# Graph layer with typed edge messages and gated recurrent node update

A Trainium2 kernel in raw Bass, and a series of changes to it. Each change is traced through the code, then its result is given.

Each block of the kernel drives one engine, and semaphores alone order the engines. Vector picks, per 128-edge row and edge type, the edge records in order (`pick_job`) and computes where they go (`row_segment`); Pool writes them to the DRAM table `lists` with indirect DMAs, as a left and a right half per job, in pieces of fixed sizes. Sync waits on `l_listed`, loads list rows unit by unit, and Pool gathers the edge ends; Vector, Scalar and Tensor then normalise, multiply and store the messages, and a later stage combines them per node group and stores the output. `pipeline` runs the first steps with integer indices, then a loop unrolled by 8, then the last steps. `check_inputs` sets `general` for inputs outside the fast path's bounds, and a separate path then computes the sums.

## The inputs

The reference program's inputs, by name, type and shape:

~~~text
x: float32 [100000, 128]
src: int32 [50000]
dst: int32 [50000]
edge_type_4: int32 [50000]
L0_gnn_W1: float32 [4, 256, 128]
L0_gnn_b1: float32 [4, 128]
L0_gnn_W2: float32 [4, 128, 128]
L0_gnn_b2: float32 [4, 128]
L0_gnn_W_ih: float32 [384, 128]
L0_gnn_W_hh: float32 [384, 128]
L0_gnn_b_ih: float32 [384]
L0_gnn_b_hh: float32 [384]
~~~

## The kernel

This version passes the check below. Parts that the changes do not touch are left out, as marked.

~~~python
from contextlib import ExitStack
import concourse.bass as bass
from concourse import mybir
F32 = mybir.dt.float32
F32R = mybir.dt.float32r
I32 = mybir.dt.int32
ALU = mybir.AluOpType
ACT = mybir.ActivationFunctionType
AX_X = mybir.AxisListType.X
P = 128
D = 128
TYPES = 4
TILES = 4
GROUP = TILES * P
HALF = GROUP // 2
WIN = 64
EPS = 1e-5
RSQRT_SEED = 0x5F3759DF
CAP_TILES = 102
CAP = CAP_TILES * P
UNITS = 2 * CAP_TILES
PITCH = 272
ROW = 2 * D + 1
TAG = 2 * D
UNROLL = 8
HEAD = 64
LAG = 20
AHEAD = 7
MARGIN = 5
PIECES = (32, 16, 8)
LONGEST = PIECES[0]
VALUE_BITS = 17
KEY_ONE = 1 << 29
PICK_OPS = 22
SPAN = (1 << 12) - 1
WRITE_FROM = 16
WRITE_EVERY = 4
WRITE_HEAD = 112
LIST_HEAD = 128
LN_COLS = 32
LN_ROOTS = 12
def groups_of(rows):
    return -(-rows // GROUP)
def due(value):
    return not isinstance(value, int) or value > 0
def within(g, count):
    return not isinstance(g, int) or 0 <= g < count
def uses(g, slot, ring, inc):
    return (g - slot) * (inc // ring) + inc
def pipeline(nc, eng, last, loop_end, step, head=HEAD):
    for i in range(0, head):
        step(i, i % UNROLL)
    with nc.Fori(head, loop_end - UNROLL + 1, UNROLL, engines=[eng.engine], hint_back_edge=True) as i:
        for j in range(UNROLL):
            step(i + j, j)
    for i in range(loop_end, last + 1):
        step(i, i % UNROLL)
def gnn_layer(nc, x, edge_rows, dst_cols, dst_flat, types, W1, b1, W2, b2, WihT, WhhT, b_ih, b_hh, out):
    NODES = x.shape[0]
    NG = groups_of(NODES)
    EG = edge_rows.shape[1]
    ECOLS = EG * TILES
    EROWS = ECOLS * P
    SEGMENTS = -(-ECOLS // P)
    BOUNDS = 2 * NG
    BP = BOUNDS // 4
    LAST = NG - 1 + LAG + 2
    LOOP_END = (UNITS - 2) // UNROLL * UNROLL
    JUNK = TYPES * CAP
    WRITES = SEGMENTS * TYPES * 2 * len(PIECES)
    lists = nc.dram_tensor("lists", (JUNK + WRITES * P * LONGEST, 2), I32, kind="Internal").ap()
    DENSE = TYPES * CAP
    MROWS = DENSE + NG * GROUP
    messages = nc.dram_tensor("messages", (MROWS, PITCH), F32, kind="Internal").ap()
    node_sums = nc.dram_tensor("node_sums", (NG * GROUP + P, D), F32, kind="Internal").ap()
    starts_dram = nc.dram_tensor("starts", (P * 16,), I32, kind="Internal").ap()
    ctx = ExitStack()
    with ctx:
        def sb(name, shape, dt=F32):
            return ctx.enter_context(nc.sbuf_tensor(name, shape, dt))
        def sem(name):
            return ctx.enter_context(nc.semaphore(name))
# ... lines 83 to 167 left out
        def borrow(buffer, at, width):
            return buffer.rearrange("p r w -> p (r w)")[:, at:at + width]
# ... lines 170 to 202 left out
        ROW_COLS = 2 * len(PIECES) * TYPES
# ... lines 204 to 239 left out
        bank = [ctx.enter_context(nc.psum_tensor(f"bank{b}", [P, GROUP], F32)) for b in range(8)]
# ... lines 241 to 347 left out
        N_WEIGHTS = 8
        N_SPLITS = 3
        NODE_TILES = NG * TILES
        LN_LAST = max(UNITS, NG - 1 + LAG - 8)
        LN_END = LN_LAST
        GENERAL_STEP = 16
        CHECK_STEP = 14
        block = ctx.enter_context(nc.Block())
        TAIL = NODES - (NG - 1) * GROUP
        parts = [(k, min(P, TAIL - k * P)) for k in range(TILES) if TAIL > k * P]
        def unit_rows(table, q, pair_):
            two = table[2 * pair_ * CAP:2 * (pair_ + 1) * CAP, :].rearrange("(t c) w -> c t w", t=2)
            return two[bass.ds((q - pair_) * (P // 2), P), :, :]
        def segment_of(q):
            return min(SEGMENTS - 1, -(-(q // 2 + 1 + MARGIN) // (P // TILES)) - 1)
        seg_rows = [min(P, ECOLS - k * P) for k in range(SEGMENTS)]
        @block.sync
        def _(sp):
            def load_segment(k):
                rows = slice(0, seg_rows[k])
                flat = slice(k * P * P, k * P * P + seg_rows[k] * P)
                sp.dma_start(type_rows[rows, k, :], types[0, flat].rearrange("(c p) -> c p", p=P)).then_inc(s_rows[k], 16)
                sp.dma_start(ends[rows, k, 1, :], dst_flat[flat].rearrange("(c p) -> c p", p=P)).then_inc(s_rows[k], 16)
# ... lines 371 to 375 left out
            sp.wait_ge(s_spread, 1)
            sp.dma_start(lists[0:TYPES * CAP, :].rearrange("(p c) k -> p (c k)", p=P), spread_rows).then_inc(s_padded, 16)
            sp.dma_start(w1[:], W1.rearrange("t (k p) o -> p t k o", p=P)).then_inc(s_weights, 16)
            sp.dma_start(w2[:], W2.rearrange("t p o -> p t o")).then_inc(s_weights, 16)
            sp.dma_start(wih[:], WihT).then_inc(s_weights, 16)
            sp.dma_start(whh[:], WhhT).then_inc(s_weights, 16)
            sp.dma_start(bih[:], b_ih).then_inc(s_weights, 16)
            sp.dma_start(bhh[:], b_hh).then_inc(s_weights, 16)
            sp.dma_start(b1_cols[:], b1.rearrange("t p -> p t"), allow_slow_non_contiguous=True).then_inc(s_weights, 16)
            sp.dma_start(b2_two[:], b2.rearrange("(a t) o -> a (t o)", a=1).to_broadcast([P, TYPES * D])
                         ).then_inc(s_weights, 16)
            def load_rows(q, m):
                s = m % UNROLL
                sp.dma_start(rows_now[:, s], unit_rows(lists, q, m % 2)).then_inc(l_loaded[s], 16)
            def wait_listed(k, pair_):
                sp.wait_ge(l_listed[k][pair_], 2 * len(PIECES) * 16)
            for q in range(2):
                wait_listed(0, q)
                load_rows(q, q)
            for n in range(2):
                sp.dma_start(pairs[:, n, :], dst_flat[n:n + EROWS].rearrange("(p c) -> p c", p=P)
                             ).then_inc(s_pairs, 16)
            def starts_and_general(i):
                if i == 7:
                    sp.wait_ge(s_starts_i, 1)
                    sp.dma_start(starts_dram.rearrange("(p c) -> p c", p=P), starts_i[:]).then_inc(s_starts_out, 16)
                    sp.wait_ge(s_starts_out, 16)
                    for n in range(2):
                        sp.dma_start(starts_two[:, n, :], starts_dram[4 * n:4 * n + 16 * BP]
                                     .rearrange("(p c) -> p c", p=BP)).then_inc(s_starts_two, 16)
                    sp.dma_start(starts[:], starts_dram[0:4 * BOUNDS].rearrange("(a n) -> a n", a=1)
# ... lines 407 to 428 left out
            def step(i, m):
# ... lines 430 to 437 left out
                if isinstance(i, int) and i == LIST_HEAD - 1:
                    for k in range(segment_of(q) + 1, SEGMENTS):
                        for pair_ in range(2):
                            wait_listed(k, pair_)
                if isinstance(i, int):
                    starts_and_general(i)
# ... lines 444 to 466 left out
            for s in range(4):
                last = (NG - 1 - s) // 4 * 4 + s
                extra = 16 * (len(parts) - 1) if last == NG - 1 else 0
                sp.wait_ge(n_stored[s], uses(last, s, 4, 16) + extra)
        @block.gpsimd
        def _(pool):
            G = nc.gpsimd
            G.iota(iota_i[:], pattern=[[1, HALF]], base=0, channel_multiplier=0)
            G.iota(part_i[:], pattern=[[0, 1]], base=0, channel_multiplier=1)
            G.iota(spread_rows.rearrange("p (a n k) -> p a n k", a=3, k=2), pattern=[[0, 3], [1, TYPES * CAP // P // 3], [0, 2]],
                   base=0, channel_multiplier=0).then_inc(s_spread, 1)
            G.iota(spare_i[:, 0:SEGMENTS * ROW_COLS], pattern=[[P * LONGEST, SEGMENTS * ROW_COLS]], base=JUNK,
                   channel_multiplier=LONGEST)
            G.iota(list_base_i, pattern=[[CAP, TYPES]], base=0, channel_multiplier=0)
            G.iota(base_i[:], pattern=[[HALF, 2 * NG]], base=0, channel_multiplier=0)
            G.iota(bound_i[:], pattern=[[HALF, 4]], base=0, channel_multiplier=4 * HALF)
            G.iota(limit_i[:], pattern=[[0, 16]], base=(AHEAD + 1) // 2 * P, channel_multiplier=P)
            G.iota(bound_line_i, pattern=[[HALF, 4 * P]], base=0, channel_multiplier=0)
            G.memset(three_halves[:], 1.5)
            G.memset(g_power[:], -0.5).then_inc(s_iota, 1)
            def write_half(h):
                job, side = h // 2, h % 2
                k, t = job // TYPES, job % TYPES
                rows = slice(0, seg_rows[k])
                source = (picks_0[rows, t, side, :] if k == 0 else picks[rows, job - TYPES, side, :])
                for z, size in enumerate(PIECES):
                    at = 2 * (LONGEST - size) if side else 0
                    written = l_listed[k][t // 2] if side else l_left[job % 2]
                    G.indirect_dma_start(lists, bass.IndirectOffsetOnAxis(ap=list_rows[rows, k, z, side, t:t + 1], axis=0),
                                         source[:, at:at + 2 * size], None).then_inc(written, 16)
            def wait_half(h):
                job, side = h // 2, h % 2
                pool.wait_ge(s_pick, PICK_OPS * (job + 1))
                pool.wait_ge(s_rowed, 1 if job < TYPES else SEGMENTS)
                if side:
                    pool.wait_ge(l_left[job % 2], (job // 2 + 1) * len(PIECES) * 16)
            def gather(q, m, ends_):
                s = m % UNROLL
                for end in ends_:
                    for t in range(2):
                        G.indirect_dma_start(e_x[:, s, 2 * end + t, :], None, x,
                                             bass.IndirectOffsetOnAxis(ap=rows_now[:, s, t, end:end + 1], axis=0)
                                             ).then_inc(e_gathered[s], 16)
            def transfers_may_start(turn):
                pool.wait_ge(l_gated, turn)
                G.tensor_tensor(gate_word[:, 0:1], g_power[0:1, 0:1], g_power[0:1, 0:1], ALU.add).then_inc(l_gated, 1)
            def general_sums():
                pool.wait_ge(s_general, 1)
                with pool.If(pool.value_load(general[:], min_val=0, max_val=1) > 0):
                    pool.wait_ge(g_cleared, 16 * (NODE_TILES + 1))
                    G.tensor_tensor(gate_word[:, 1:2], g_power[0:1, 0:1], g_power[0:1, 0:1], ALU.add).then_inc(g_gated, 1)
                    with pool.Fori(0, ECOLS) as c:
                        pool.wait_ge(g_indexed, c + 1)
                        pool.wait_ge(g_gated, 3 * c + 1)
                        G.tensor_tensor(gate_word[:, 1:2], g_power[0:1, 0:1], g_power[0:1, 0:1], ALU.add).then_inc(g_gated, 1)
                        for end in range(2):
# ... lines 523 to 525 left out
                        G.indirect_dma_start(g_sum, None, node_sums,
                                             bass.IndirectOffsetOnAxis(ap=g_idx[:, 2:3], axis=0)).then_inc(g_fetched, 16)
                        pool.wait_ge(g_vared, c + 1)
                        G.tensor_tensor(g_rstd[:], g_var[:], g_power[:], ALU.pow).then_inc(g_rooted, 1)
                        pool.wait_ge(g_summed, c + 1)
                        pool.wait_ge(g_gated, 3 * c + 2)
                        G.tensor_tensor(gate_word[:, 1:2], g_power[0:1, 0:1], g_power[0:1, 0:1], ALU.add).then_inc(g_gated, 1)
                        G.indirect_dma_start(node_sums, bass.IndirectOffsetOnAxis(ap=g_idx[:, 2:3], axis=0),
                                             g_sum, None).then_inc(g_scattered, 16)
                        pool.wait_ge(g_scattered, 16 * c + 16)
                        pool.wait_ge(g_gated, 3 * c + 3)
                        G.tensor_tensor(gate_word[:, 1:2], g_power[0:1, 0:1], g_power[0:1, 0:1], ALU.add).then_inc(g_gated, 1)
            pool.wait_ge(s_iota, 1)
            G.tensor_tensor(gate_word[:, 0:1], g_power[0:1, 0:1], g_power[0:1, 0:1], ALU.add).then_inc(l_gated, 1)
            pool.wait_ge(s_padded, 16)
            for h in range(2 * TYPES):
                wait_half(h)
                transfers_may_start(h + 1)
                write_half(h)
            def relative_tags(g, m):
                s = m % 4
                if not within(g, NG):
                    return
                if isinstance(g, int) and g == 0:
                    pool.wait_ge(s_bases, 1)
                pool.wait_ge(n_windowed[s], uses(g, s, 4, 128))
                if due(g - 1):
                    pool.wait_ge(n_seled, g - 1)
                G.tensor_tensor(n_rel[:, s % 2, :].rearrange("p (h k) -> p h k", h=2),
                                n_win[:, s, :, TAG].bitcast(F32).rearrange("p (h k) -> p h k", h=2),
                                base[:, bass.ds(2 * g, 2)].unsqueeze(2).to_broadcast([P, 2, 2]), ALU.add).then_inc(n_reled, 1)
            def inverse_roots(i, m):
                first = i - 5
                if m % 4 != 1 or not within(first, LN_END):
                    return
                slot = (m - 5) % UNROLL // 4
                made = [0]
                def linked(ins, count=1):
                    made[0] += count
                    ins.then_inc(ln_ops, count)
                    pool.wait_ge(ln_ops, first * (LN_ROOTS // 4) + made[0])
                pool.wait_ge(ln_seeded, first + 4)
                for old, new in ((root, root2), (root2, root), (root, None)):
                    linked(G.tensor_tensor(root_t[:], old[:], old[:], ALU.mult))
                    linked(G.tensor_tensor(root_u[:], root_t[:], half_var[:], ALU.mult))
                    linked(G.tensor_tensor(root_t[:], three_halves[:], root_u[:], ALU.subtract), 1 if new is not None else 2)
                    if new is not None:
                        linked(G.tensor_tensor(new[:], root_t[:], old[:], ALU.mult))
                if due(first - 4):
                    pool.wait_ge(e_normed, first - 4)
                if due(first - LAG + 5):
                    pool.wait_ge(n_normed, first - LAG + 5)
                G.tensor_tensor(rstd[:, slot, :], root_t[:], root[:], ALU.mult).then_inc(ln_rooted, 4)
            def half_of(i):
                if not isinstance(i, int) or i < WRITE_FROM or (i - WRITE_FROM) % WRITE_EVERY:
                    return None
                h = 2 * TYPES + (i - WRITE_FROM) // WRITE_EVERY
                return h if h < 2 * TYPES * SEGMENTS else None
            def step(i, m):
                h = half_of(i)
                if within(i, UNITS):
                    pool.wait_ge(l_loaded[m % UNROLL], uses(i, m % UNROLL, UNROLL, 16))
                    if due(i - 7):
                        pool.wait_ge(e_normed, i - 7)
                if h is not None:
                    wait_half(h)
# ... lines 592 to 603 left out
                if isinstance(i, int) and i == 3:
                    pool.wait_ge(s_rank_i, 1)
                    for b in range(4):
                        for k, table in enumerate((dst_flat[0:EROWS], types[0, :])):
# ... lines 608 to 614 left out
        def _(dve):
            V = nc.vector
            chain = [0]
            def link(ins):
                chain[0] += 1
                ins.then_inc(s_prep, 1)
                dve.wait_ge(s_prep, chain[0])
# ... lines 622 to 640 left out
            def count_segment(k):
                rows = slice(0, seg_rows[k])
                dve.wait_ge(s_rows[k], 32)
                link(V.tensor_scalar(real[rows, :], ends[rows, k, 1, :], float(NODES), None, ALU.is_lt))
                link(V.scalar_tensor_tensor(out=kind_rows[rows, :], in0=type_rows[rows, k, :], scalar=1.0,
                                            in1=real[rows, :], op0=ALU.add, op1=ALU.mult))
                for t in range(TYPES):
                    ins = V.tensor_scalar(masks[rows, k, t, :], kind_rows[rows, :], float(t + 1), None, ALU.is_equal)
                link(ins)
                V.memset(counted[rows, k, TYPES:], 1.0)
                link(V.tensor_reduce(counted[rows, k, 0:TYPES], masks[rows, k, :, :].bitcast(F32), AX_X, ALU.add))
                V.tensor_copy(counted_r[:, k, :], counted[:, k, :]).then_inc(s_counted, 1)
            def turn_sources():
                dve.wait_ge(s_edges, 16)
                V.tensor_copy(src_f.rearrange("p (g j) -> p g j", j=TILES), edge_cols[:, :, 0:TILES]).then_inc(s_src, 1)
            def key_segment(k):
                rows = slice(0, seg_rows[k])
                V.tensor_copy(first_f[rows, k:k + 1], ends[rows, k, 1, 0:1])
                link(V.tensor_copy(last_f[rows, k:k + 1], ends[rows, k, 1, P - 1:P]))
                V.tensor_scalar(far_end[rows, k:k + 1], first_f[rows, k:k + 1], float(SPAN), None, ALU.add)
                link(V.tensor_scalar(key_top[rows, k:k + 1], first_f[rows, k:k + 1],
                                     float(SPAN + (KEY_ONE >> VALUE_BITS)), float(1 << VALUE_BITS), ALU.add, ALU.mult))
                link(V.tensor_scalar(key_rise[rows, :], ends[rows, k, 1, :], -float(1 << VALUE_BITS), key_top[rows, k:k + 1],
                                     ALU.mult, ALU.add))
                V.tensor_scalar(key_level[rows, :], key_rise[rows, :], float(KEY_ONE),
                                float(KEY_ONE + (SPAN << VALUE_BITS)), ALU.max, ALU.min)
                dve.wait_ge(s_src_turned, SEGMENTS)
                link(V.tensor_copy(ends[rows, k, 0, :], bank[1][rows, k * P:(k + 1) * P]))
                link(V.tensor_tensor(keys[rows, k, 0, :], key_level[rows, :], ends[rows, k, 0, :], ALU.bitwise_or))
                link(V.tensor_tensor(keys[rows, k, 1, :], keys[rows, k, 0, :],
                                     turn_mask[rows, 1:2].to_broadcast([seg_rows[k], P]), ALU.bitwise_xor))
            def row_segment(k):
                rows = slice(0, seg_rows[k])
                n = seg_rows[k]
                dve.wait_ge(s_based, k + 1)
                link(V.scalar_tensor_tensor(out=found_here[rows, :], in0=bank[2][rows, k * TYPES:(k + 1) * TYPES],
                                            scalar=float(max(P * (k * P // TILES - MARGIN), 0)),
                                            in1=counted[rows, k, 0:TYPES], op0=ALU.is_ge, op1=ALU.mult))
                V.tensor_tensor(first_row[rows, :], bank[2][rows, k * TYPES:(k + 1) * TYPES], list_base[rows, :], ALU.add)
                for z, size in enumerate(PIECES):
                    ins = V.tensor_scalar(over[rows, z, :], found_here[rows, :], float(size), None, ALU.is_ge)
                link(ins)
                for z, size in enumerate(PIECES):
                    V.scalar_tensor_tensor(out=chosen[rows, z, :], in0=found_here[rows, :], scalar=float(2 * size),
                                           in1=over[rows, z, :], op0=ALU.is_le if z == 0 else ALU.is_lt, op1=ALU.mult)
                    V.scalar_tensor_tensor(out=target[rows, z, 1, :], in0=found_here[rows, :], scalar=-float(size),
                                           in1=first_row[rows, :], op0=ALU.add, op1=ALU.add)
                link(V.tensor_copy(target[rows, :, 0, :], first_row[rows, :].unsqueeze(1).to_broadcast([n, len(PIECES), TYPES])))
                link(V.tensor_tensor(target[rows], target[rows], spare_rows[rows, k], ALU.subtract))
                link(V.tensor_tensor(target[rows], target[rows],
                                     chosen[rows].unsqueeze(2).to_broadcast([n, len(PIECES), 2, TYPES]), ALU.mult))
                V.tensor_tensor(list_rows[rows, k], target[rows], spare_rows[rows, k], ALU.add).then_inc(s_rowed, 1)
            def pick_job(job):
                k, t = job // TYPES, job % TYPES
                rows = slice(0, seg_rows[k])
                out = (picks_0[rows, t] if k == 0 else picks[rows, job - TYPES]).rearrange("p s (n e) -> p s n e", e=2)
                def after(n):
                    dve.wait_ge(s_pick, PICK_OPS * job + n)
                V.tensor_tensor(pick_in[rows], keys[rows, k].bitcast(F32),
                                masks[rows, k, t, :].bitcast(F32).unsqueeze(1).to_broadcast([seg_rows[k], 2, P]), ALU.mult
                                ).then_inc(s_pick, 1)
                after(1)
                for n in range(LONGEST // 8):
                    cols = slice(8 * n, 8 * n + 8)
                    for side in range(2):
                        if n:
                            after(4 * n - 2 + side)
                            V.match_replace(out=pick_in[rows, side, :], in_to_replace=tops[rows, side, 8 * n - 8:8 * n],
                                            in_values=pick_in[rows, side, :], imm_value=0.0).then_inc(s_pick, 1)
                    for side in range(2):
                        if n:
                            after(4 * n + side)
                        V.max(out=tops[rows, side, cols], in_=pick_in[rows, side, :]).then_inc(s_pick, 1)
                after(15)
                V.tensor_tensor(forward[rows], tops[rows].bitcast(I32),
                                turn_mask[rows].unsqueeze(2).to_broadcast([seg_rows[k], 2, LONGEST]), ALU.bitwise_xor
                                ).then_inc(s_pick, 1)
                after(16)
                V.tensor_tensor(levels[rows], forward[rows],
                                level_mask[rows].unsqueeze(2).to_broadcast([seg_rows[k], 2, LONGEST]), ALU.bitwise_and
                                ).then_inc(s_pick, 1)
                for side in range(2):
                    turned = forward[rows, side, ::-1] if side else forward[rows, side, :]
                    V.tensor_tensor(out[:, side, :, 0], turned, value_mask[rows].to_broadcast([seg_rows[k], LONGEST]),
                                    ALU.bitwise_and).then_inc(s_pick, 1)
                after(17)
                V.tensor_scalar(heights[rows], levels[rows], -1.0 / (1 << VALUE_BITS), far_end[rows, k:k + 1], ALU.mult, ALU.add
                                ).then_inc(s_pick, 1)
                after(20)
                for side in range(2):
                    turned = heights[rows, side, ::-1] if side else heights[rows, side, :]
                    V.tensor_scalar(out[:, side, :, 1], turned, float(NODES - 1), 0.0, ALU.min, ALU.max).then_inc(s_pick, 1)
            def keep_records():
                dve.wait_ge(s_dst, 16)
                V.tensor_copy(dst_f[:], dst_i[:])
                for k in range(2):
                    V.tensor_copy(records[:, :, k:k + 1].rearrange("p (g j) a -> p g (j a)", j=TILES),
                                  edge_cols[:, :, k * TILES:(k + 1) * TILES])
            def type_edges():
# ... lines 740 to 748 left out
                for t in range(TYPES):
                    V.tensor_scalar(place, type_cols, float(t), None, ALU.is_equal).then_inc(g_type_rows, 1)
                    dve.wait_ge(g_type_rows, 3 + 2 * t)
                    V.scalar_tensor_tensor(out=is_type[:, t, :], in0=dst_f[:], scalar=float(NODES), in1=place,
                                           op0=ALU.is_lt, op1=ALU.mult).then_inc(g_type_rows, 1)
                    dve.wait_ge(g_type_rows, 4 + 2 * t)
            def prepare_weights():
# ... lines 756 to 768 left out
            def rank_bounds():
                V.tensor_copy(bound[:], bound_i[:])
                link(V.tensor_copy(bound_line, bound_line_i))
                for k in range(SEGMENTS):
                    rows = slice(0, seg_rows[k])
                    ins = V.tensor_scalar(passed[rows, k, :], bound_line[rows, :], last_f[rows, k:k + 1], None, ALU.is_gt)
                ins.then_inc(s_passed, 1)
                dve.wait_ge(s_ranked, 1)
                link(V.tensor_copy(ranked[:], bank[3][:, 0:4 * (TYPES + 1)].rearrange("p (b t) -> p b t", b=4)))
                V.tensor_scalar(rank_i[:], ranked[:, :, TYPES], float(ECOLS - 1), None, ALU.min).then_inc(s_rank_i, 1)
            def list_totals():
                link(V.tensor_copy(listed[:], bank[3][:, 64:64 + SEGMENTS * TYPES].rearrange("p (k t) -> p k t", k=SEGMENTS)))
                for k in range(1, SEGMENTS):
                    link(V.tensor_tensor(listed[:, k, :], listed[:, k, :], listed[:, k - 1, :], ALU.add))
            def find_starts():
                dve.wait_ge(s_found, 16 * 8)
                link(V.tensor_copy(found_f, found))
                link(V.tensor_tensor(smaller, found_f[:, 0], bound[:].unsqueeze(2).to_broadcast([P, 4, P]), ALU.is_lt))
                for t in range(TYPES):
                    link(V.scalar_tensor_tensor(out=mine, in0=found_f[:, 1], scalar=float(t), in1=smaller,
                                                op0=ALU.is_equal, op1=ALU.mult))
                    link(V.tensor_reduce(count[:, :, t:t + 1].rearrange("p b a -> p (b a)"), mine, AX_X, ALU.add))
                    link(V.scalar_tensor_tensor(out=starts_f[:, :, t], in0=ranked[:, :, t], scalar=float(t * CAP),
                                                in1=count[:, :, t], op0=ALU.add, op1=ALU.add))
                V.tensor_copy(starts_i[:], starts_f[:].rearrange("p b t -> p (b t)")).then_inc(s_starts_i, 1)
            def check_inputs():
                dve.wait_ge(s_pairs, 32)
                link(V.tensor_tensor(descends, pairs[:, 0, :], pairs[:, 1, :], ALU.is_gt))
                V.tensor_reduce(odd[:, 0:1], descends, AX_X, ALU.add)
                list_totals()
                counts = counted[:, :, 0:TYPES]
                sizes = sized[:].rearrange("p (k t) -> p k t", k=SEGMENTS)
                for k in range(SEGMENTS - 1):
                    link(V.tensor_scalar(short[:, k, :], listed[:, SEGMENTS - 1, :],
                                         float(P * ((k + 1) * P // TILES - MARGIN)), None, ALU.min))
                link(V.tensor_tensor(short[:], listed[:, 0:SEGMENTS - 1, :], short[:], ALU.is_lt))
                V.tensor_reduce(odd[:, 1:2], short[:].rearrange("p k t -> p (k t)"), AX_X, ALU.add)
                link(V.tensor_scalar(sizes, counts, float(2 * LONGEST), None, ALU.is_gt))
                link(V.tensor_reduce(odd[:, 5:6], sized[:], AX_X, ALU.add))
                link(V.scalar_tensor_tensor(out=sizes, in0=counts, scalar=float(PIECES[-1]), in1=counts,
                                            op0=ALU.is_lt, op1=ALU.mult))
                link(V.tensor_reduce(odd[:, 6:7], sized[:], AX_X, ALU.add))
                link(V.tensor_tensor(far_end[:], last_f[:], first_f[:], ALU.subtract))
                link(V.tensor_scalar(far_end[:], far_end[:], float(SPAN), None, ALU.is_gt))
                link(V.tensor_reduce(odd[:, 7:8], far_end[:], AX_X, ALU.add))
                totals = listed[:, SEGMENTS - 1, :]
                link(V.tensor_scalar(odd_some[:, 0:4], totals, float(WIN), None, ALU.is_lt))
                link(V.tensor_scalar(odd_some[:, 4:8], totals, float(CAP - WIN), None, ALU.is_gt))
                link(V.tensor_reduce(odd[:, 2:3], odd_some[:, 0:8], AX_X, ALU.add))
                dve.wait_ge(s_starts_two, 32)
                link(V.tensor_tensor(odd_some[0:BP, :], starts_two[:, 1, :], starts_two[:, 0, :], ALU.subtract))
                link(V.tensor_scalar(odd_some[0:BP, :], odd_some[0:BP, :], float(WIN), None, ALU.is_gt))
                link(V.tensor_reduce(odd[0:BP, 3:4], odd_some[0:BP, :], AX_X, ALU.add))
                link(V.tensor_scalar(limit[:], limit_i[:], float(CAP), float(-WIN), ALU.min, ALU.add))
                limits = limit[:].rearrange("p (b t) -> p b t", t=TYPES)
                late = odd_some[:].rearrange("p (b t) -> p b t", t=TYPES)
                for t in range(TYPES):
                    ins = V.scalar_tensor_tensor(out=late[0:BP, :, t], in0=limits[0:BP, :, t], scalar=float(t * CAP),
                                                 in1=starts_f[0:BP, :, t], op0=ALU.add, op1=ALU.is_lt)
                link(ins)
                link(V.tensor_reduce(odd[0:BP, 4:5], odd_some[0:BP, :], AX_X, ALU.add))
                V.tensor_reduce(odd_sum[:], odd[:], AX_X, ALU.add).then_inc(s_odd, 1)
                dve.wait_ge(s_odd_summed, 1)
                V.tensor_scalar(general[:], bank[BT[0]][0:1, 0:1], 0.5, None, ALU.is_gt).then_inc(s_general, 1)
            def general_sums():
                dve.wait_ge(s_general, 1)
                with dve.If(dve.value_load(general[:], min_val=0, max_val=1) > 0):
# ... lines 836 to 887 left out
                    with dve.Fori(0, NODE_TILES) as n:
# ... lines 889 to 891 left out
                        dve.wait_ge(g_blank, 2 * n + 3)
                        V.tensor_scalar(g_tag[:], g_tag[:], float(P), None, ALU.add).then_inc(g_blank, 1)
                        dve.wait_ge(g_blank, 2 * n + 4)
                        V.tensor_tensor(g_row_out[:, D:2 * D].bitcast(F32R), g_row_in, g_row_out[:, 0:D],
                                        ALU.subtract).then_inc(g_split, 1)
                    dve.wait_ge(s_starts, 16)
                    windows = starts[:].rearrange("p (b t) -> p b t", t=TYPES)
# ... lines 899 to 901 left out
            def tile_pair_stats(slot, col, rows):
                return V.bn_stats(bn[:, slot, col:col + 2, :].rearrange("p k c -> p (k c)"),
                                  rows.rearrange("p t d -> p d t"))
            def edge_stats(q, m):
                s, r = m % UNROLL, m % 4
                dve.wait_ge(e_gathered[s], uses(q, s, UNROLL, 64))
                for k in range(0, 4, 2):
                    last = tile_pair_stats(s // 4, 8 * r + k, e_x[:, s, k:k + 2, :])
                return last
            def node_stats(g, m, batch_m):
                s, r, slot = m % UNROLL, batch_m % 4, batch_m % UNROLL // 4
                tail = isinstance(g, int) and g == NG - 1
                dve.wait_ge(n_loaded[s], uses(g, s, UNROLL, 16) + (16 * (len(parts) - 1) if tail else 0))
                for k in range(0, TILES, 2):
                    last = tile_pair_stats(slot, 8 * r + 4 + k,
                                           n_x[:, s, k * D:(k + 2) * D].rearrange("p (t d) -> p t d", t=2))
                return last
            def ln_part(i, m, place):
# ... lines 920 to 924 left out
                if (third, place) == (0, 5):
                    dve.wait_ge(n_stats, min(i, LN_LAST) if isinstance(i, int) else i)
                    if due(first):
                        dve.wait_ge(ln_rooted, first)
# ... lines 929 to 938 left out
            def step(i, m):
                g, s = i - LAG - 2, (m - LAG - 2) % 4
                if within(g, NG):
                    dve.wait_ge(n_back, g + 1)
                    if due(g - 3):
                        dve.wait_ge(n_stored[s], uses(g - 4, s, 4, 16))
                    V.tensor_tensor(n_out[:, s, :], n_xh[:, s, :], bank[BHN][:], ALU.subtract).then_inc(n_outed, 1)
                q, s = i - 10, (m - 10) % UNROLL
                if within(q, UNITS):
                    dve.wait_ge(e_high, q + 1)
                    V.tensor_tensor(e_msg[:, s, :, D:2 * D],
                                    bank[BE1][:, message_part].rearrange("p (t d) -> p t d", t=2),
                                    e_msg[:, s, :, 0:D].bitcast(F32), ALU.subtract).then_inc(e_low, 1)
                ln_part(i, m, 0)
                g, s = i - LAG + 1, (m - LAG + 1) % 4
# ... lines 954 to 978 left out
                if within(g, NG):
                    dve.wait_ge(n_hhi, g + 1)
                    V.tensor_tensor(n_h_lo[:, s % 2, :], bank[BT[s % 2]][:], n_h_hi[:, s % 2, :].bitcast(F32),
                                    ALU.subtract).then_inc(n_hlo, 1)
                ln_part(i, m, 4)
                if within(g, NG):
                    dve.wait_ge(n_ahi, g + 1)
                    V.tensor_tensor(n_a_lo[:, s % 2, :], bank[BA][:], n_a_hi[:, s % 2, :].bitcast(F32),
                                    ALU.subtract).then_inc(n_alo, 1)
                if within(i - LAG + 8, NG):
                    last = node_stats(i - LAG + 8, m - LAG + 8, m - 1)
# ... lines 990 to 998 left out
                if within(g, NG):
                    dve.wait_ge(n_ned, g + 1)
                    V.tensor_tensor(n_d[:, s, :], bank[BT[s]][:], n_n[:, s, :], ALU.subtract).then_inc(n_ded, 1)
                ln_part(i, m, 6)
                if within(g, NG):
# ... lines 1004 to 1025 left out
            def jobs_of(i):
                if not isinstance(i, int) or not 1 <= i < CHECK_STEP:
                    return range(0)
                total, steps = TYPES * (SEGMENTS - 1), CHECK_STEP - 1
                return range(TYPES + total * (i - 1) // steps, TYPES + total * i // steps)
# ... lines 1031 to 1040 left out
        def _(act):
            A = nc.scalar
# ... lines 1043 to 1045 left out
            def wait_norm(i, m):
                third = (m - 7) % 4
                act.wait_ge(ln_shifted, i - 7 - third + 4)
                return (m - 7) % UNROLL // 4, 8 * third
            def normalise_edges(i, m, tiles):
                q, s = i - 7, (m - 7) % UNROLL
                if not within(q, UNITS):
                    return
                slot, col = wait_norm(i, m)
                if 0 in tiles and due(q - 1):
                    act.wait_ge(e_turned, q - 1)
                for k in tiles:
                    last = A.activation(e_h[:, s % 2, k, :], e_x[:, s, k, :], ACT.Relu,
                                        scale=rstd[:, slot, col + k:col + k + 1], bias=shift[:, slot, col + k:col + k + 1])
                if 3 in tiles:
                    last.then_inc(e_normed, 1)
# ... lines 1062 to 1092 left out
            def store_messages(i, m):
                q, s = i - 10, (m - 10) % UNROLL
                if within(q, UNITS):
                    act.wait_ge(e_low, q + 1)
                    act.dma_start(unit_rows(messages, q, m % 2)[:, :, 0:ROW], e_msg[:, s, :, 0:ROW].bitcast(F32)
                                  ).then_inc(e_stored[s], 16)
            def store_out(i, m):
                g, s = i - LAG - 2, (m - LAG - 2) % 4
                if not within(g, NG):
                    return
                act.wait_ge(n_outed, g + 1)
                if isinstance(g, int) and g == NG - 1:
                    for k, rows in parts:
                        act.dma_start(out[g * GROUP + k * P:g * GROUP + k * P + rows, :],
                                      n_out[0:rows, s, k * D:(k + 1) * D]).then_inc(n_stored[s], 16)
                else:
                    act.dma_start(out[bass.ds(g * GROUP, GROUP), :].rearrange("(k p) d -> p k d", p=P),
                                  n_out[:, s, :].rearrange("p (k d) -> p k d", k=TILES)).then_inc(n_stored[s], 16)
# ... lines 1111 to 1171 left out
        def _(pe):
            T = nc.tensor
# ... lines 1174 to 1178 left out
            def place_segment(k):
                pe.wait_ge(s_counted, k + 1)
                o = bank[2][0:seg_rows[k], k * TYPES:(k + 1) * TYPES]
                for earlier in range(k):
                    T.matmul(o, ones_r[:, 0:seg_rows[k]], counted_r[:, earlier, 0:TYPES], start=earlier == 0, stop=False)
                T.matmul(o, above_r[:, 0:seg_rows[k]], counted_r[:, k, 0:TYPES], start=k == 0, stop=True).then_inc(s_based, 1)
# ... lines 1185 to 1198 left out
            def product(o, w_hi, w_lo, v_hi, v_lo, start, stop, onto):
                start = start and not onto
                T.matmul(o, w_hi, v_hi, start=start, stop=False, skip_group_check=onto)
                T.matmul(o, w_hi, v_lo, start=False, stop=False, skip_group_check=onto)
                return T.matmul(o, w_lo, v_hi, start=False, stop=stop, skip_group_check=onto)
            def gate(b, row, s, sources, onto=False):
                cols = slice(row * D, (row + 1) * D)
                for n, source in enumerate(sources):
                    w_hi, w_lo, v_hi, v_lo = {"h": (whh_hi, whh_lo, n_h_hi, n_h_lo),
                                              "a": (wih_hi, wih_lo, n_a_hi, n_a_lo)}[source]
                    last = product(bank[b][:], w_hi[:, cols], w_lo[:, cols], v_hi[:, s, :], v_lo[:, s, :],
                                   n == 0, n == len(sources) - 1, onto)
                return last
# ... lines 1212 to 1324 left out
def kernel(**inputs):
# ... lines 1326 to 1352 left out
    args = [nc.dram_tensor(f"in_{name}", a.shape, mybir.dt.from_np(a.dtype), kind="ExternalInput").ap()
            for name, a in arrays.items()]
    out = nc.dram_tensor("out_0", arrays["x"].shape, F32, kind="ExternalOutput").ap()
# ... lines 1356 to 1359 left out
~~~

## The check

Each version is built for the chip and then run in the instruction-level simulator with its race detector on. The run must end, and the outputs must be finite and agree with the reference within bounds. A version can fail by a data race (a PSUM bank conflict among them), a semaphore race, a deadlock, NaN or inf, wrong values, a read of memory that it has not written, or a refusal by the build. The simulator fills memory that was never written with NaN and refuses most reads of bytes that still belong to an earlier tile.

## Change 1, to the kernel above

~~~diff
--- before.py
+++ after.py
@@ -28,14 +28,16 @@
 AHEAD = 7
 MARGIN = 5
 PIECES = (32, 16, 8)
+FIRST_PIECES = (26, 13)
 LONGEST = PIECES[0]
+FIRST_HALVES = (0, 2, 1, 4, 3, 6, 5, 7)
 VALUE_BITS = 17
 KEY_ONE = 1 << 29
 PICK_OPS = 22
 SPAN = (1 << 12) - 1
-WRITE_FROM = 16
+WRITE_FROM = 20
 WRITE_EVERY = 4
-WRITE_HEAD = 112
+WRITE_HEAD = 120
 LIST_HEAD = 128
 LN_COLS = 32
 LN_ROOTS = 12
~~~

The change moves the first interleaved list write from step 16 to step 20, raises `WRITE_HEAD` from 112 to 120, and adds the constants `FIRST_PIECES` and `FIRST_HALVES`. Two things are to be checked: whether every half that `half_of` yields falls on an integer step below `WRITE_HEAD`, and whether each segment's `l_listed` count is reached before the Pool queue waits on an `l_loaded` that depends on it.

`half_of` takes `i` = 20, 24, 28 and so on, and yields `h = 2 * TYPES + (i - WRITE_FROM) // WRITE_EVERY`, from 8 up to below `2 * TYPES * SEGMENTS`. `bank[1][rows, k * P:(k + 1) * P]` has to lie in 512 columns, so there are at most four segments. `h` therefore goes no further than 31, on step 20 + 4 * 23 = 112. That is below 120, which is a multiple of `UNROLL`. The two tuples are new names, and the diff adds no line that reads them.

Each `l_listed[k][pair_]` gets two types times three pieces times 16, the 96 that `wait_listed` asks for. Segment 1's halves fall on steps 20 to 48, segment 2's on 52 to 80, segment 3's on 84 to 112.

`segment_of` first returns 1 at unit 54, 2 at unit 118 and 3 at unit 182. Pool step `i` waits on `l_loaded` for unit `i`, so steps 48, 80 and 112 wait for units that need earlier segments only. Sync's wait for the remaining segments stands at step 127. Each write is issued before a dependent load is awaited.

Verdict: it passes the check.

Result: the version passed the check.

## Change 2, to the kernel above

~~~diff
--- before.py
+++ after.py
@@ -28,7 +28,9 @@
 AHEAD = 7
 MARGIN = 5
 PIECES = (32, 16, 8)
+FIRST_PIECES = (26, 13)
 LONGEST = PIECES[0]
+FIRST_HALVES = (0, 2, 1, 4, 3, 6, 5, 7)
 VALUE_BITS = 17
 KEY_ONE = 1 << 29
 PICK_OPS = 22
@@ -39,6 +41,10 @@
 LIST_HEAD = 128
 LN_COLS = 32
 LN_ROOTS = 12
+def pieces_of(k):
+    return FIRST_PIECES if k == 0 else PIECES
+def left_writes(job):
+    return sum(len(pieces_of(n // TYPES)) for n in range(job % 2, job + 1, 2))
 def groups_of(rows):
     return -(-rows // GROUP)
 def due(value):
@@ -388,7 +394,7 @@
                 s = m % UNROLL
                 sp.dma_start(rows_now[:, s], unit_rows(lists, q, m % 2)).then_inc(l_loaded[s], 16)
             def wait_listed(k, pair_):
-                sp.wait_ge(l_listed[k][pair_], 2 * len(PIECES) * 16)
+                sp.wait_ge(l_listed[k][pair_], 2 * len(pieces_of(k)) * 16)
             for q in range(2):
                 wait_listed(0, q)
                 load_rows(q, q)
@@ -489,7 +495,7 @@
                 k, t = job // TYPES, job % TYPES
                 rows = slice(0, seg_rows[k])
                 source = (picks_0[rows, t, side, :] if k == 0 else picks[rows, job - TYPES, side, :])
-                for z, size in enumerate(PIECES):
+                for z, size in enumerate(pieces_of(k)):
                     at = 2 * (LONGEST - size) if side else 0
                     written = l_listed[k][t // 2] if side else l_left[job % 2]
                     G.indirect_dma_start(lists, bass.IndirectOffsetOnAxis(ap=list_rows[rows, k, z, side, t:t + 1], axis=0),
@@ -499,7 +505,7 @@
                 pool.wait_ge(s_pick, PICK_OPS * (job + 1))
                 pool.wait_ge(s_rowed, 1 if job < TYPES else SEGMENTS)
                 if side:
-                    pool.wait_ge(l_left[job % 2], (job // 2 + 1) * len(PIECES) * 16)
+                    pool.wait_ge(l_left[job % 2], left_writes(job) * 16)
             def gather(q, m, ends_):
                 s = m % UNROLL
                 for end in ends_:
@@ -538,9 +544,9 @@
             pool.wait_ge(s_iota, 1)
             G.tensor_tensor(gate_word[:, 0:1], g_power[0:1, 0:1], g_power[0:1, 0:1], ALU.add).then_inc(l_gated, 1)
             pool.wait_ge(s_padded, 16)
-            for h in range(2 * TYPES):
+            for turn, h in enumerate(FIRST_HALVES):
                 wait_half(h)
-                transfers_may_start(h + 1)
+                transfers_may_start(turn + 1)
                 write_half(h)
             def relative_tags(g, m):
                 s = m % 4
@@ -677,10 +683,10 @@
                                             scalar=float(max(P * (k * P // TILES - MARGIN), 0)),
                                             in1=counted[rows, k, 0:TYPES], op0=ALU.is_ge, op1=ALU.mult))
                 V.tensor_tensor(first_row[rows, :], bank[2][rows, k * TYPES:(k + 1) * TYPES], list_base[rows, :], ALU.add)
-                for z, size in enumerate(PIECES):
+                for z, size in enumerate(pieces_of(k)):
                     ins = V.tensor_scalar(over[rows, z, :], found_here[rows, :], float(size), None, ALU.is_ge)
                 link(ins)
-                for z, size in enumerate(PIECES):
+                for z, size in enumerate(pieces_of(k)):
                     V.scalar_tensor_tensor(out=chosen[rows, z, :], in0=found_here[rows, :], scalar=float(2 * size),
                                            in1=over[rows, z, :], op0=ALU.is_le if z == 0 else ALU.is_lt, op1=ALU.mult)
                     V.scalar_tensor_tensor(out=target[rows, z, 1, :], in0=found_here[rows, :], scalar=-float(size),
@@ -796,17 +802,19 @@
                 link(V.tensor_tensor(descends, pairs[:, 0, :], pairs[:, 1, :], ALU.is_gt))
                 V.tensor_reduce(odd[:, 0:1], descends, AX_X, ALU.add)
                 list_totals()
-                counts = counted[:, :, 0:TYPES]
                 sizes = sized[:].rearrange("p (k t) -> p k t", k=SEGMENTS)
                 for k in range(SEGMENTS - 1):
                     link(V.tensor_scalar(short[:, k, :], listed[:, SEGMENTS - 1, :],
                                          float(P * ((k + 1) * P // TILES - MARGIN)), None, ALU.min))
                 link(V.tensor_tensor(short[:], listed[:, 0:SEGMENTS - 1, :], short[:], ALU.is_lt))
                 V.tensor_reduce(odd[:, 1:2], short[:].rearrange("p k t -> p (k t)"), AX_X, ALU.add)
-                link(V.tensor_scalar(sizes, counts, float(2 * LONGEST), None, ALU.is_gt))
+                V.tensor_scalar(sizes[:, 0, :], counted[:, 0, 0:TYPES], float(2 * FIRST_PIECES[0]), None, ALU.is_gt)
+                link(V.tensor_scalar(sizes[:, 1:, :], counted[:, 1:, 0:TYPES], float(2 * LONGEST), None, ALU.is_gt))
                 link(V.tensor_reduce(odd[:, 5:6], sized[:], AX_X, ALU.add))
-                link(V.scalar_tensor_tensor(out=sizes, in0=counts, scalar=float(PIECES[-1]), in1=counts,
-                                            op0=ALU.is_lt, op1=ALU.mult))
+                V.scalar_tensor_tensor(out=sizes[:, 0, :], in0=counted[:, 0, 0:TYPES], scalar=float(FIRST_PIECES[-1]),
+                                       in1=counted[:, 0, 0:TYPES], op0=ALU.is_lt, op1=ALU.mult)
+                link(V.scalar_tensor_tensor(out=sizes[:, 1:, :], in0=counted[:, 1:, 0:TYPES], scalar=float(PIECES[-1]),
+                                            in1=counted[:, 1:, 0:TYPES], op0=ALU.is_lt, op1=ALU.mult))
                 link(V.tensor_reduce(odd[:, 6:7], sized[:], AX_X, ALU.add))
                 link(V.tensor_tensor(far_end[:], last_f[:], first_f[:], ALU.subtract))
                 link(V.tensor_scalar(far_end[:], far_end[:], float(SPAN), None, ALU.is_gt))
~~~

The change gives segment 0 the pieces (26, 13) in its list writes, wait counts, row targets and input checks, and issues its halves in `FIRST_HALVES` order. Two things are to be checked: whether every `l_left` and `l_listed` wait matches the writes issued before it, and whether all entries of `target` and `chosen` that `row_segment` reads for segment 0 have been written.

`left_writes` gives 2, 2, 4, 4 for jobs 0 to 3, so right halves 1, 3, 5, 7 wait for 32, 32, 64, 64. In the order 0, 2, 1, 4, 3, 6, 5, 7, `l_left[0]` has had two writes issued before half 1 and four before half 5; `l_left[1]` has two before half 3 and four before half 7. Each `l_listed[0][pair_]` gets 2 types * 2 pieces * 16 = 64, which `wait_listed` asks for. The counts agree.

In `row_segment` with `k` = 0 both piece loops run `z` = 0 and 1. The `tensor_copy` then fills `target[rows, :, 0, :]` for three `z`, so `target[rows, 2, 1, :]` has no writer. Segment 0 is the first call, since `wait_half` takes `s_rowed` at 1 as enough for its jobs. `V.tensor_tensor(target[rows], target[rows], spare_rows[rows, k], ALU.subtract)` reads all three pieces.

That is a read of unwritten scratch, ahead of the same fault in `chosen`. On a chip the junk would reach only `list_rows[rows, 0, 2]`, which `write_half` does not use; the check refuses the read itself.

Verdict: it reads memory that it has not written, or goes out of bounds.

Result: the version read memory that it had not written, or went out of bounds.

~~~text
RuntimeError: Attempt to read data for sbuf tensor e_msg (id: 64) accessed memory that's partially uninitialized
~~~

## Change 3, to the kernel above

~~~diff
--- before.py
+++ after.py
@@ -28,7 +28,9 @@
 AHEAD = 7
 MARGIN = 5
 PIECES = (32, 16, 8)
+FIRST_PIECES = (26, 13)
 LONGEST = PIECES[0]
+FIRST_HALVES = (0, 2, 1, 4, 3, 6, 5, 7)
 VALUE_BITS = 17
 KEY_ONE = 1 << 29
 PICK_OPS = 22
@@ -538,9 +540,9 @@
             pool.wait_ge(s_iota, 1)
             G.tensor_tensor(gate_word[:, 0:1], g_power[0:1, 0:1], g_power[0:1, 0:1], ALU.add).then_inc(l_gated, 1)
             pool.wait_ge(s_padded, 16)
-            for h in range(2 * TYPES):
+            for turn, h in enumerate(FIRST_HALVES):
                 wait_half(h)
-                transfers_may_start(h + 1)
+                transfers_may_start(turn + 1)
                 write_half(h)
             def relative_tags(g, m):
                 s = m % 4
~~~

The change issues the eight segment-0 halves in `FIRST_HALVES` order, passes the loop position to `transfers_may_start`, and adds the constant `FIRST_PIECES`. Two things are to be checked: whether each right half's wait on `l_left` in `wait_half` still covers exactly its own job's left writes, and whether the `l_gated` counts awaited by `transfers_may_start` follow the new issue order.

A left half adds three writes of 16 to `l_left[job % 2]`, and a right half waits for `(job // 2 + 1) * len(PIECES) * 16`: 48, 48, 96, 96 for jobs 0 to 3. The order is 0, 2, 1, 4, 3, 6, 5, 7. Before half 1, `l_left[0]` has only job 0's 48 issued; before half 3, `l_left[1]` has only job 1's 48, because half 4 uses `l_left[0]`. Before half 5, `l_left[0]` has 96, and before half 7, `l_left[1]` has 96. Each wait equals everything issued on its semaphore, so it covers its own job's left writes and no other sum can meet it.

`l_gated` is raised to 1 before the loop, and each `transfers_may_start` waits and then adds 1. The argument `turn + 1` runs 1 to 8 in loop order, equal to the count issued so far, and leaves 9 after the loop.

The tuple holds each of 0 to 7 once, so `l_listed[0][pair_]` still gets 2 * 3 * 16 = 96, which `wait_listed` asks for. `FIRST_PIECES` is read by no added line.

Verdict: it passes the check.

Result: the version passed the check.

## Change 4, on top of change 3

~~~diff
--- before.py
+++ after.py
@@ -41,6 +41,10 @@
 LIST_HEAD = 128
 LN_COLS = 32
 LN_ROOTS = 12
+def pieces_of(k):
+    return FIRST_PIECES if k == 0 else PIECES
+def left_writes(job):
+    return sum(len(pieces_of(n // TYPES)) for n in range(job % 2, job + 1, 2))
 def groups_of(rows):
     return -(-rows // GROUP)
 def due(value):
@@ -390,7 +394,7 @@
                 s = m % UNROLL
                 sp.dma_start(rows_now[:, s], unit_rows(lists, q, m % 2)).then_inc(l_loaded[s], 16)
             def wait_listed(k, pair_):
-                sp.wait_ge(l_listed[k][pair_], 2 * len(PIECES) * 16)
+                sp.wait_ge(l_listed[k][pair_], 2 * len(pieces_of(k)) * 16)
             for q in range(2):
                 wait_listed(0, q)
                 load_rows(q, q)
@@ -491,7 +495,7 @@
                 k, t = job // TYPES, job % TYPES
                 rows = slice(0, seg_rows[k])
                 source = (picks_0[rows, t, side, :] if k == 0 else picks[rows, job - TYPES, side, :])
-                for z, size in enumerate(PIECES):
+                for z, size in enumerate(pieces_of(k)):
                     at = 2 * (LONGEST - size) if side else 0
                     written = l_listed[k][t // 2] if side else l_left[job % 2]
                     G.indirect_dma_start(lists, bass.IndirectOffsetOnAxis(ap=list_rows[rows, k, z, side, t:t + 1], axis=0),
@@ -501,7 +505,7 @@
                 pool.wait_ge(s_pick, PICK_OPS * (job + 1))
                 pool.wait_ge(s_rowed, 1 if job < TYPES else SEGMENTS)
                 if side:
-                    pool.wait_ge(l_left[job % 2], (job // 2 + 1) * len(PIECES) * 16)
+                    pool.wait_ge(l_left[job % 2], left_writes(job) * 16)
             def gather(q, m, ends_):
                 s = m % UNROLL
                 for end in ends_:
~~~

The change makes `write_half`, `wait_half` and `wait_listed` take segment 0's piece sizes and counts from `FIRST_PIECES` through `pieces_of` and `left_writes`. Two things are to be checked: whether the `l_left` and `l_listed` waits equal the increments of the writes issued, and whether the rows that `row_segment` puts in `list_rows` for segment 0 fit the piece sizes that `write_half` sends.

For segment 0 a left half now issues two writes, so `l_left[0]` and `l_left[1]` stand at 32 after one job each and 64 after two. `left_writes` gives 2, 2, 4, 4 for jobs 0 to 3, hence the same 32, 32, 64, 64. The right halves add 2 * 2 * 16 = 64 to each `l_listed[0][pair_]`, and `wait_listed` asks for 64. The counts hold.

`row_segment` still loops over `PIECES`, so its rows are for sizes 32, 16, 8. Take 32 records of one type in a row: `z` = 0 is chosen, the left row is `first_row`, and the right row is `first_row` + 32 - 32. `write_half` sends records 0 to 25 left, then with `at = 2 * (LONGEST - size)` = 12 it sends records 6 to 31 to that same row.

List rows 0 to 25 end up with records 6 to 31, and rows 26 to 31 keep the padding from `spread_rows`; six edges are lost. Counts from 8 to 15 have only `z` = 2 chosen, which is never sent. `check_inputs` looks at `counted`, not at `lists`, and still admits 8 to 64, so the output is computed from wrong edges.

Verdict: it gives wrong values.

Result: the version gave wrong values.

~~~text
output 0 (100000, 128): relative error 2.272e-02 (under 2e-2 is asked for); farthest at (18462, 0): 3.9875588417053223 for 2.1907756328582764
~~~

## Change 5, on top of change 3

~~~diff
--- before.py
+++ after.py
@@ -41,6 +41,10 @@
 LIST_HEAD = 128
 LN_COLS = 32
 LN_ROOTS = 12
+def pieces_of(k):
+    return FIRST_PIECES if k == 0 else PIECES
+def left_writes(job):
+    return sum(len(pieces_of(n // TYPES)) for n in range(job % 2, job + 1, 2))
 def groups_of(rows):
     return -(-rows // GROUP)
 def due(value):
@@ -491,7 +495,7 @@
                 k, t = job // TYPES, job % TYPES
                 rows = slice(0, seg_rows[k])
                 source = (picks_0[rows, t, side, :] if k == 0 else picks[rows, job - TYPES, side, :])
-                for z, size in enumerate(PIECES):
+                for z, size in enumerate(pieces_of(k)):
                     at = 2 * (LONGEST - size) if side else 0
                     written = l_listed[k][t // 2] if side else l_left[job % 2]
                     G.indirect_dma_start(lists, bass.IndirectOffsetOnAxis(ap=list_rows[rows, k, z, side, t:t + 1], axis=0),
@@ -501,7 +505,7 @@
                 pool.wait_ge(s_pick, PICK_OPS * (job + 1))
                 pool.wait_ge(s_rowed, 1 if job < TYPES else SEGMENTS)
                 if side:
-                    pool.wait_ge(l_left[job % 2], (job // 2 + 1) * len(PIECES) * 16)
+                    pool.wait_ge(l_left[job % 2], left_writes(job) * 16)
             def gather(q, m, ends_):
                 s = m % UNROLL
                 for end in ends_:
@@ -679,19 +683,22 @@
                                             scalar=float(max(P * (k * P // TILES - MARGIN), 0)),
                                             in1=counted[rows, k, 0:TYPES], op0=ALU.is_ge, op1=ALU.mult))
                 V.tensor_tensor(first_row[rows, :], bank[2][rows, k * TYPES:(k + 1) * TYPES], list_base[rows, :], ALU.add)
-                for z, size in enumerate(PIECES):
+                for z, size in enumerate(pieces_of(k)):
                     ins = V.tensor_scalar(over[rows, z, :], found_here[rows, :], float(size), None, ALU.is_ge)
                 link(ins)
-                for z, size in enumerate(PIECES):
+                for z, size in enumerate(pieces_of(k)):
                     V.scalar_tensor_tensor(out=chosen[rows, z, :], in0=found_here[rows, :], scalar=float(2 * size),
                                            in1=over[rows, z, :], op0=ALU.is_le if z == 0 else ALU.is_lt, op1=ALU.mult)
                     V.scalar_tensor_tensor(out=target[rows, z, 1, :], in0=found_here[rows, :], scalar=-float(size),
                                            in1=first_row[rows, :], op0=ALU.add, op1=ALU.add)
-                link(V.tensor_copy(target[rows, :, 0, :], first_row[rows, :].unsqueeze(1).to_broadcast([n, len(PIECES), TYPES])))
-                link(V.tensor_tensor(target[rows], target[rows], spare_rows[rows, k], ALU.subtract))
-                link(V.tensor_tensor(target[rows], target[rows],
-                                     chosen[rows].unsqueeze(2).to_broadcast([n, len(PIECES), 2, TYPES]), ALU.mult))
-                V.tensor_tensor(list_rows[rows, k], target[rows], spare_rows[rows, k], ALU.add).then_inc(s_rowed, 1)
+                nz = len(pieces_of(k))
+                link(V.tensor_copy(target[rows, 0:nz, 0, :],
+                                   first_row[rows, :].unsqueeze(1).to_broadcast([n, nz, TYPES])))
+                link(V.tensor_tensor(target[rows, 0:nz], target[rows, 0:nz], spare_rows[rows, k, 0:nz], ALU.subtract))
+                link(V.tensor_tensor(target[rows, 0:nz], target[rows, 0:nz],
+                                     chosen[rows, 0:nz].unsqueeze(2).to_broadcast([n, nz, 2, TYPES]), ALU.mult))
+                V.tensor_tensor(list_rows[rows, k, 0:nz], target[rows, 0:nz], spare_rows[rows, k, 0:nz], ALU.add
+                                ).then_inc(s_rowed, 1)
             def pick_job(job):
                 k, t = job // TYPES, job % TYPES
                 rows = slice(0, seg_rows[k])
@@ -798,17 +805,19 @@
                 link(V.tensor_tensor(descends, pairs[:, 0, :], pairs[:, 1, :], ALU.is_gt))
                 V.tensor_reduce(odd[:, 0:1], descends, AX_X, ALU.add)
                 list_totals()
-                counts = counted[:, :, 0:TYPES]
                 sizes = sized[:].rearrange("p (k t) -> p k t", k=SEGMENTS)
                 for k in range(SEGMENTS - 1):
                     link(V.tensor_scalar(short[:, k, :], listed[:, SEGMENTS - 1, :],
                                          float(P * ((k + 1) * P // TILES - MARGIN)), None, ALU.min))
                 link(V.tensor_tensor(short[:], listed[:, 0:SEGMENTS - 1, :], short[:], ALU.is_lt))
                 V.tensor_reduce(odd[:, 1:2], short[:].rearrange("p k t -> p (k t)"), AX_X, ALU.add)
-                link(V.tensor_scalar(sizes, counts, float(2 * LONGEST), None, ALU.is_gt))
+                V.tensor_scalar(sizes[:, 0, :], counted[:, 0, 0:TYPES], float(2 * FIRST_PIECES[0]), None, ALU.is_gt)
+                link(V.tensor_scalar(sizes[:, 1:, :], counted[:, 1:, 0:TYPES], float(2 * LONGEST), None, ALU.is_gt))
                 link(V.tensor_reduce(odd[:, 5:6], sized[:], AX_X, ALU.add))
-                link(V.scalar_tensor_tensor(out=sizes, in0=counts, scalar=float(PIECES[-1]), in1=counts,
-                                            op0=ALU.is_lt, op1=ALU.mult))
+                V.scalar_tensor_tensor(out=sizes[:, 0, :], in0=counted[:, 0, 0:TYPES], scalar=float(FIRST_PIECES[-1]),
+                                       in1=counted[:, 0, 0:TYPES], op0=ALU.is_lt, op1=ALU.mult)
+                link(V.scalar_tensor_tensor(out=sizes[:, 1:, :], in0=counted[:, 1:, 0:TYPES], scalar=float(PIECES[-1]),
+                                            in1=counted[:, 1:, 0:TYPES], op0=ALU.is_lt, op1=ALU.mult))
                 link(V.tensor_reduce(odd[:, 6:7], sized[:], AX_X, ALU.add))
                 link(V.tensor_tensor(far_end[:], last_f[:], first_f[:], ALU.subtract))
                 link(V.tensor_scalar(far_end[:], far_end[:], float(SPAN), None, ALU.is_gt))
~~~

The change applies `FIRST_PIECES` to segment 0 in `write_half`, in the `l_left` wait, in `row_segment`, whose operands are cut to `nz` pieces, and in `check_inputs`. Two things are to be checked: whether the `l_listed` count awaited in `wait_listed` equals what segment 0's right halves add, and whether `row_segment` writes every `target`, `chosen` and `list_rows` entry that is later read.

With `pieces_of(0)` of length two, `write_half` adds 16 twice per right half. `l_listed[0][0]` is raised by the right halves of types 0 and 1 only, to 2 * 2 * 16 = 64. Halves from 8 on have `k` of 1 or more and raise other semaphores. `wait_listed` still waits for `2 * len(PIECES) * 16` = 96, so Sync stops at `wait_listed(0, q)` with `q` = 0.

`load_rows(0, 0)` stands behind that wait, so `l_loaded[0]` stays at 0. Pool finishes its eight halves and at step 0 needs `l_loaded[0]` at 16 before gathering. Without those four gathers `e_gathered[0]` never reaches the 64 that Vector's `edge_stats` waits for. Without the statistics `ln_shifted` never reaches 4, where Scalar's `wait_norm` stands. No write that could raise `l_listed[0][0]` is left, and all four engines stay stopped.

In `row_segment`, both loops fill `z` = 0 and 1, and the later operands are cut to `0:nz`. `list_rows[rows, 0, 0:2]` is written in full, and `write_half` reads only that. This place holds.

Verdict: it deadlocks.

Result: the version deadlocked.

~~~text
DeadlockException: Deadlock detected!
simulate(): machine quiescent with 61 timeline(s) still parked — deadlock:
  core 0 I-12688: parked on SemWait { wait: SyncWait { sync_type: semaphore, id: 180, ant_name: Some("e_gathered0"), wait_mode: sem_ge_imm, wait_value: Some(64), wait_reg: None }, receive_overhead_ns: 7 }
  core 0 I-12689: parked on DeviceAcquire { device: Engine { engine: DVE, component: WAIT_STAGE }, role: OTHER, parts: DeviceParts { mask: 65535, mode: 0 } }
  core 0 I-12690: parked on DeviceAcquire { device: Engine { engine: DVE, component: WAIT_STAGE }, role: OTHER, parts: DeviceParts { mask: 65535, mode: 0 } }
  core 0 I-12691: parked on DeviceAcquire { device: Engine { engine: DVE, component: WAIT_STAGE }, role: OTHER, parts: DeviceParts { mask: 65535, mode: 0 } }
[cut]
~~~

## Change 6, on top of change 3

~~~diff
--- before.py
+++ after.py
@@ -41,6 +41,10 @@
 LIST_HEAD = 128
 LN_COLS = 32
 LN_ROOTS = 12
+def pieces_of(k):
+    return FIRST_PIECES if k == 0 else PIECES
+def left_writes(job):
+    return sum(len(pieces_of(n // TYPES)) for n in range(job % 2, job + 1, 2))
 def groups_of(rows):
     return -(-rows // GROUP)
 def due(value):
@@ -501,7 +505,7 @@
                 pool.wait_ge(s_pick, PICK_OPS * (job + 1))
                 pool.wait_ge(s_rowed, 1 if job < TYPES else SEGMENTS)
                 if side:
-                    pool.wait_ge(l_left[job % 2], (job // 2 + 1) * len(PIECES) * 16)
+                    pool.wait_ge(l_left[job % 2], left_writes(job) * 16)
             def gather(q, m, ends_):
                 s = m % UNROLL
                 for end in ends_:
@@ -798,17 +802,19 @@
                 link(V.tensor_tensor(descends, pairs[:, 0, :], pairs[:, 1, :], ALU.is_gt))
                 V.tensor_reduce(odd[:, 0:1], descends, AX_X, ALU.add)
                 list_totals()
-                counts = counted[:, :, 0:TYPES]
                 sizes = sized[:].rearrange("p (k t) -> p k t", k=SEGMENTS)
                 for k in range(SEGMENTS - 1):
                     link(V.tensor_scalar(short[:, k, :], listed[:, SEGMENTS - 1, :],
                                          float(P * ((k + 1) * P // TILES - MARGIN)), None, ALU.min))
                 link(V.tensor_tensor(short[:], listed[:, 0:SEGMENTS - 1, :], short[:], ALU.is_lt))
                 V.tensor_reduce(odd[:, 1:2], short[:].rearrange("p k t -> p (k t)"), AX_X, ALU.add)
-                link(V.tensor_scalar(sizes, counts, float(2 * LONGEST), None, ALU.is_gt))
+                V.tensor_scalar(sizes[:, 0, :], counted[:, 0, 0:TYPES], float(2 * FIRST_PIECES[0]), None, ALU.is_gt)
+                link(V.tensor_scalar(sizes[:, 1:, :], counted[:, 1:, 0:TYPES], float(2 * LONGEST), None, ALU.is_gt))
                 link(V.tensor_reduce(odd[:, 5:6], sized[:], AX_X, ALU.add))
-                link(V.scalar_tensor_tensor(out=sizes, in0=counts, scalar=float(PIECES[-1]), in1=counts,
-                                            op0=ALU.is_lt, op1=ALU.mult))
+                V.scalar_tensor_tensor(out=sizes[:, 0, :], in0=counted[:, 0, 0:TYPES], scalar=float(FIRST_PIECES[-1]),
+                                       in1=counted[:, 0, 0:TYPES], op0=ALU.is_lt, op1=ALU.mult)
+                link(V.scalar_tensor_tensor(out=sizes[:, 1:, :], in0=counted[:, 1:, 0:TYPES], scalar=float(PIECES[-1]),
+                                            in1=counted[:, 1:, 0:TYPES], op0=ALU.is_lt, op1=ALU.mult))
                 link(V.tensor_reduce(odd[:, 6:7], sized[:], AX_X, ALU.add))
                 link(V.tensor_tensor(far_end[:], last_f[:], first_f[:], ALU.subtract))
                 link(V.tensor_scalar(far_end[:], far_end[:], float(SPAN), None, ALU.is_gt))
~~~

The change computes the `l_left` wait in `wait_half` with `left_writes` and makes `check_inputs` test segment 0's counts against `FIRST_PIECES`. Two things are to be checked: whether the `l_left` count awaited before a right half covers every left write that `write_half` issued for that job, and whether the segment-0 bounds in `check_inputs` admit only counts that the pieces written can cover.

`write_half` still runs over `PIECES`, so the left half of job 0 issues three indirect writes, each adding 16 to `l_left[0]`, 48 in all. `left_writes(0)` is `len(FIRST_PIECES)` = 2, so half 1 waits for `l_left[0]` at 32. Half 2, issued between them, uses `l_left[1]`.

The Trainium skill's page "DMA: Bandwidth & Descriptors" says that a DMA's 16 engines post their increments independently, and that DMAs in flight on one semaphore can fill each other's counts. The 32 can therefore come from the first and second writes, from the second and third, or from parts of all three. The wait does not say which left writes have landed: a semaphore race.

In `check_inputs`, segment 0 is flagged above 2 * 26 = 52 and, when nonzero, below 13. The written pieces 32, 16, 8 cover 8 to 64, so every admitted count is covered; this place holds.

Verdict: it fails with a semaphore race.

Result: the version failed with a semaphore race.

~~~text
SemaphoreRace: Pool (I-8521) waits for semaphore $162 l_left0 >= 32, which can be met by Pool (I-8498) (incremented it to 16), Pool (I-8501) (incremented it to 32) and also by Pool (I-8501) (incremented it to 32), Pool (I-8504) (incremented it to 48): on hardware the wait may pass after either.
~~~
